# A change to a kernel

A Trainium2 kernel in raw Bass. Each change is traced through the code before it is run; then its result is given, and at the end why.

## The inputs

From the reference program:

~~~python
kernel_name = 'mk_prb_d2_jaxref_r8_12c26e'
~~~

The reference program's inputs, by name, type and shape:

~~~text
L0_attn_x: float32 [16, 512, 128]
L0_attn_W_qkv: float32 [384, 128]
L0_attn_W_o: float32 [128, 128]
L0_ffn_W1: float32 [512, 128]
L0_ffn_b1: float32 [512]
L0_ffn_W2: float32 [128, 512]
L0_ffn_b2: float32 [128]
L1_attn_ln_w: float32 [4, 128]
L1_attn_ln_b: float32 [4, 128]
L1_attn_log_dt: float32 [4, 128]
L1_attn_A_re_log: float32 [4, 128, 32]
L1_attn_A_im: float32 [4, 128, 32]
L1_attn_C_re: float32 [4, 128, 32]
L1_attn_C_im: float32 [4, 128, 32]
L1_attn_D_skip: float32 [4, 128]
L1_attn_W_out: float32 [4, 256, 128]
L1_attn_b_out: float32 [4, 256]
L1_ffn_router_w: float32 [128, 8]
L1_ffn_router_b: float32 [8]
L1_ffn_expert_w: float32 [8, 128, 128]
L1_ffn_expert_b: float32 [8, 128]
~~~

## The kernel

This version passes the check below. Parts that the changes do not touch are left out, as marked.

~~~python
import math
from contextlib import ExitStack
import numpy as np
import concourse.bass as bass
from concourse import mybir
FP32 = mybir.dt.float32
BF16 = mybir.dt.bfloat16
ALU = mybir.AluOpType
ACT = mybir.ActivationFunctionType
AX = mybir.AxisListType
B, S, D = 16, 512, 128
P = 128
C = S // P
# ... lines 14 to 18 left out
NL, NM = 4, 32
# ... lines 20 to 57 left out
        for m, at in enumerate((low, high)):
# ... lines 59 to 78 left out
    first = by4_sin
# ... lines 80 to 93 left out
def at(n, per, k):
    return n * per + k
def attention(nc, io, x1_dram, NB=B):
# ... lines 97 to 101 left out
    def sem(name):
        return ctx.enter_context(nc.semaphore(name))
    with ctx:
# ... lines 105 to 119 left out
        stats = sb("stats", [P, C, 6])
        mv = sb("mv", [P, C, 2])
        rstd = sb("rstd", [P, C])
# ... lines 123 to 244 left out
        def _(sp):
            class Sync:
                def before(self):
# ... lines 248 to 254 left out
                    sp.dma_start(qs[ROW_POS:ROW_POS + 12, 0], io["pos_q"]).then_inc(even_pos, 16)
                    sp.dma_start(ks[ROW_POS:ROW_POS + 12, 0], io["pos_k"]).then_inc(even_pos, 16)
                def load_x(self, n, par):
                    sp.dma_start(x_sb[:, par], io["x"][n].rearrange("(c p) d -> p c d", p=P)).then_inc(x_loaded, 16)
# ... lines 259 to 264 left out
                def pre(self, n):
# ... lines 266 to 268 left out
                    sp.dma_start(qs[ROW_POS:ROW_POS + 12, 1], io["pos_q"]).then_inc(odd_pos, 16)
                    sp.dma_start(ks[ROW_POS:ROW_POS + 12, 1], io["pos_k"]).then_inc(odd_pos, 16)
# ... lines 271 to 296 left out
        def _(pool):
            class Pool:
# ... lines 299 to 304 left out
                def low(self, n, which):
                    pool.wait_ge(qk_mid, at(n, 2, which + 1))
                    nc.gpsimd.tensor_tensor(parts[:, which, 2, :], rest[:, which, :], parts[:, which, 1, :],
                                            ALU.subtract).then_inc(qk_split, 1)
                def rstd(self, n):
                    pool.wait_ge(ln_eps, at(n, 1, 1))
                    nc.gpsimd.tensor_tensor(rstd[:, :], rstd[:, :], minus_half[:, :], ALU.pow).then_inc(ln_rstd, 1)
# ... lines 312 to 404 left out
        def _(dve):
            class Vector:
# ... lines 407 to 428 left out
                def layer_norm(self, n, par):
                    dve.wait_ge(x_loaded, at(n, 16, 16))
                    for c in range(C):
                        nc.vector.bn_stats(stats[:, c, :], x_sb[:, par, c, :]).then_inc(ln_stat, 1)
                    dve.wait_ge(ln_stat, at(n, C, C))
                    dve.nop(nofuse=True)
                    for c in range(C):
                        nc.vector.bn_aggr(mv[:, c, :], stats[:, c, :]).then_inc(ln_mv, 1)
                    dve.wait_ge(ln_mv, at(n, C, C))
                    nc.vector.tensor_scalar(rstd[:, :], mv[:, :, 1], EPS, None, ALU.add).then_inc(ln_eps, 1)
                def apply_norm(self, n, par):
                    dve.wait_ge(ln_rstd, at(n, 1, 1))
                    for c in range(C):
                        nc.vector.tensor_scalar(xn[:, c, :], x_sb[:, par, c, :], mv[:, c, 0:1], rstd[:, c:c + 1],
                                                ALU.subtract, ALU.mult).then_inc(ln_done, 1)
                def rest(self, n, which):
                    dve.wait_ge(qk_high, at(n, 2, which + 1))
                    nc.vector.tensor_tensor(rest[:, which, :], misc_ps[:, :], parts[:, which, 0, :], ALU.subtract).then_inc(qk_rest, 1)
# ... lines 447 to 455 left out
                def slot(self, n, par, front, back, nxt):
                    for g in range(G):
                        pm, pk = pv_unit(n, g)
                        for kind, i in unit_steps(g, front, back, nxt):
# ... lines 460 to 469 left out
                            if kind == "mrow":
# ... lines 471 to 477 left out
                                nc.vector.scalar_tensor_tensor(mrow[:, k % 2, 1, :], misc_ps[0:HG * C, 0:P], -1.0,
                                                               mrow[:, k % 2, 0, :], ALU.mult, ALU.subtract).then_inc(mrow_taken, 1)
# ... lines 480 to 503 left out
                            if kind == "ffn2":
                                dve.wait_ge(ffn2_put, at(n, 1, 1))
                                nc.vector.tensor_tensor(xr[:, par], misc_ps[:, :].rearrange("p (c d) -> p c d", c=C),
                                                        x_sb[:, par], ALU.add).then_inc(ffn2_taken, 1)
                            if kind == "out":
# ... lines 509 to 511 left out
                                nc.vector.tensor_tensor(x1[:, :, :], misc_ps[:, :].rearrange("p (c d) -> p c d", c=C),
                                                        xr[:, 1 - par], ALU.add).then_inc(out_taken, 1)
# ... lines 514 to 650 left out
def conv_kernels(nc, io, k_dram, kf, bias_y):
# ... lines 652 to 656 left out
    def sem(name):
        return ctx.enter_context(nc.semaphore(name))
# ... lines 659 to 665 left out
    with ctx:
        par = sb("par", [P, 5, LP, D])
# ... lines 668 to 709 left out
        def _(sp):
            for i in range(5):
                sp.dma_start(par[:, i], io["s4d_par"][:, i]).then_inc(k_loaded, 16)
            sp.dma_start(phase[:, :], io["phase"]).then_inc(k_loaded, 16)
            sp.dma_start(steps[:, :], io["steps"].partition_broadcast(P)).then_inc(k_loaded, 16)
            sp.dma_start(ident2[:, :], io["ident"]).then_inc(t_loaded, 16)
            sp.dma_start(skip[:, :], io["D_skipT"]).then_inc(t_loaded, 16)
            sp.dma_start(bias[:, :], io["ln_bT"]).then_inc(t_loaded, 16)
            sp.dma_start(kdft[:, :, :], io["kdft"]).then_inc(t_loaded, 16)
            sp.dma_start(prefix[:, :, :], io["prefix"]).then_inc(t_loaded, 16)
            sp.dma_start(w_bc[:, :, :], io["ln_w"].partition_broadcast(P)).then_inc(t_loaded, 16)
            for lp in range(LP):
                sp.wait_ge(k_taken, (lp + 1) * QN)
                for lay in (2 * lp, 2 * lp + 1):
                    for i in range(4):
                        dst = k_dram[lay].rearrange("(g i) (a b) -> i a g b", i=4, b=NB_)[i]
                        sp.dma_start(dst, k_out[32 * i:32 * i + 32, lay]).then_inc(k_stored, 16)
# ... lines 727 to 731 left out
        def _(dve):
# ... lines 733 to 748 left out
            p_ = lambda i: par[:, i].rearrange("p a b -> p (a b)")
            DT, X, Y, TH, R, SN, SH, EM, ER, EI, T1, T2, T3 = (f(i) for i in range(13))
            def angles(ci):
                lp, q = chunks[ci]
                hs = slice(lp * D + q * QW, lp * D + (q + 1) * QW)
                for kind, width, unit, out, done in (("v", NB_, 1.0, r_v, v_angles), ("u", NA, float(NB_), r_u, u_angles)):
# ... lines 755 to 760 left out
                    if kind == "v":
                        ts(a, a, phase[:, 0:1], None, ALU.add)
                        if ci >= 2:
                            dve.wait_ge(v_ready, ci - 1)
                    ts(t, a, MAGIC, None, ALU.add)
                    do(nc.vector.scalar_tensor_tensor(r, t, -MAGIC, a, ALU.add, ALU.subtract), done)
            def u_table(ci):
# ... lines 768 to 771 left out
                do(nc.vector.scalar_tensor_tensor(w3(r_u), w3(r_u), -0.5, EM[:, hs].unsqueeze(2).to_broadcast([P, QW, NA]),
                                                  ALU.add, ALU.mult))
                dve.wait_ge(sine_part, ci + 1)
                tt(r_u[:, ci % 2], r_u[:, ci % 2], s_u[:, ci % 2], ALU.add)
# ... lines 776 to 782 left out
            tt(Y, p_(2), DT, ALU.mult)
            do(nc.vector.scalar_tensor_tensor(X, p_(1), -1.0, DT, ALU.mult, ALU.mult), x_ready)
            ts(T1, Y, 1 / TWO_PI, None, ALU.mult)
            ts(T1, T1, MAGIC, -MAGIC, ALU.add, ALU.add)
            do(nc.vector.scalar_tensor_tensor(R, T1, -C1, Y, ALU.mult, ALU.add))
            do(nc.vector.scalar_tensor_tensor(R, T1, -C2, R, ALU.mult, ALU.add))
            do(nc.vector.scalar_tensor_tensor(R, T1, -C3, R, ALU.mult, ALU.add))
# ... lines 790 to 794 left out
            ts(T1, TH, -1.0, 1.0, ALU.mult, ALU.add)
# ... lines 796 to 798 left out
            ts(T1, T2, 1.0, None, ALU.add)
            tt(ER, EM, T1, ALU.mult)
            tt(ER, ER, T2, ALU.add)
            do(nc.vector.scalar_tensor_tensor(EI, EM, 1.0, SN, ALU.add, ALU.mult))
            tt(T1, p_(1), p_(1), ALU.mult)
            tt(T2, p_(2), p_(2), ALU.mult)
            tt(T1, T1, T2, ALU.add)
            do(nc.vector.reciprocal(T1, T1))
            tt(T2, ER, p_(1), ALU.mult)
            tt(R, EI, p_(2), ALU.mult)
            tt(T2, R, T2, ALU.subtract)
            tt(T2, T2, T1, ALU.mult)
            tt(R, EI, p_(1), ALU.mult)
            tt(SN, ER, p_(2), ALU.mult)
            do(nc.vector.scalar_tensor_tensor(R, R, -1.0, SN, ALU.mult, ALU.subtract))
            tt(R, R, T1, ALU.mult)
            tt(SN, p_(3), T2, ALU.mult)
            tt(SH, p_(4), R, ALU.mult)
            tt(SN, SN, SH, ALU.subtract)
            ts(SN, SN, phase[:, 1:2], 2.0, ALU.mult, ALU.mult)
            tt(ER, p_(3), R, ALU.mult)
            tt(EI, p_(4), T2, ALU.mult)
            tt(ER, ER, EI, ALU.add)
            ts(ER, ER, -2.0, None, ALU.mult)
            ts(T1, ER, phase[:, 3:4], None, ALU.mult)
            do(nc.vector.scalar_tensor_tensor(EM, SN, phase[:, 2:3], T1, ALU.mult, ALU.add))
            ts(T1, ER, phase[:, 4:5], None, ALU.mult)
            do(nc.vector.scalar_tensor_tensor(TH, SN, phase[:, 5:6], T1, ALU.mult, ALU.add), coef_ready)
# ... lines 827 to 831 left out
            for lay in range(NL):
                dve.wait_ge(f_taken, F_BANKS * (lay // 2 + 1))
                w12 = w_bc[:, lay, :].unsqueeze(1).to_broadcast([P, 12, D])
                nc.vector.tensor_tensor(kf[:, lay], kf[:, lay], w12, ALU.mult).then_inc(weighted, 1)
# ... lines 836 to 853 left out
        def _(act):
# ... lines 855 to 860 left out
            nc.scalar.activation(f(3), f(1), ACT.Tanh, scale=0.5).then_inc(act_small, 1)
            act.wait_ge(angle_ready, 1)
            nc.scalar.activation(f(5), f(4), ACT.Sin).then_inc(act_small, 1)
            nc.scalar.activation(f(6), f(4), ACT.Sin, scale=0.5).then_inc(act_small, 1)
            for b in range(NB_):
                last = nc.scalar.activation(ex_v[:, :, b], f(1), ACT.Exp, scale=float(b))
            last.then_inc(ex_ready, 1)
            for a in range(NA):
                last = nc.scalar.activation(ex_u[:, :, a], f(1), ACT.Exp, scale=float(NB_ * a))
            last.then_inc(ex_ready, 1)
            def sines(ci):
                act.wait_ge(v_angles, ci + 1)
                nc.scalar.activation(r_v[:, ci % 2], r_v[:, ci % 2], ACT.Sin, scale=-2 * PI).then_inc(v_sine, 1)
# ... lines 874 to 876 left out
                nc.scalar.activation(s_u[:, ci % 2], r_u[:, ci % 2], ACT.Sin, scale=-2 * PI).then_inc(u_sine, 1)
                nc.scalar.activation(r_u[:, ci % 2], r_u[:, ci % 2], ACT.Sin, scale=PI).then_inc(half_sine, 1)
# ... lines 879 to 889 left out
            def finish(lp):
                act.wait_ge(t_loaded, 16 * 6)
                act.wait_ge(k_back, 16 * (lp + 1))
                for l2 in range(2):
                    last = nc.scalar.activation(k_hl[:, l2, 0:1], k_hl[:, l2, 0:1], ACT.Identity, bias=skip[:, 2 * lp + l2:2 * lp + l2 + 1])
                last.then_inc(skip_in, 1)
                act.wait_ge(tr_put, lp + 1)
                nc.scalar.activation(k_lh[:, :, :, :].rearrange("p c l d -> p l c d"),
                                     t_ps[:, :, :].rearrange("p l (c d) -> p l c d", c=C), ACT.Copy).then_inc(tr_taken, 1)
            def take_transform(lp, banks):
                pair = slice(2 * lp, 2 * lp + 2)
                for j in banks:
# ... lines 902 to 904 left out
                    last = nc.scalar.activation(kf[:, pair, 2 * j:2 * j + n, :], src, ACT.Copy)
                    if j < 2:
                        last = nc.scalar.activation(kf[:, pair, 8 + max(1, 2 * j):10 + 2 * j, :], src[:, :, 1 - j:2, :], ACT.Copy)
                    last.then_inc(f_taken, 1)
            def take_bias(lp):
                for l2 in range(2):
                    act.wait_ge(b_put, 2 * lp + l2 + 1)
                    nc.scalar.activation(bias_y[:, 2 * lp + l2, :], t_ps[:, l2, :], ACT.Copy,
                                         scale=bias[:, 2 * lp + l2:2 * lp + l2 + 1]).then_inc(b_taken, 1)
# ... lines 914 to 918 left out
            finish(0)
# ... lines 920 to 925 left out
            for lp in range(1, LP):
                finish(lp)
# ... lines 928 to 930 left out
        def _(pe):
# ... lines 932 to 976 left out
            transform(0, (2, 3, 4))
            bias_sums(0)
            for lp in range(1, LP):
# ... lines 980 to 988 stand in the diff
    def pb(name, shape, dt=FP32):
        return ctx.enter_context(nc.psum_tensor(name, shape, dt))
    def sem(name):
        return ctx.enter_context(nc.semaphore(name))
    with ctx:
# ... lines 994 to 1011 left out
        st2 = sb("st2", [P, NS, C, 6])
# ... lines 1013 to 1021 left out
        xh = sb("xh", [P, C, D])
# ... lines 1023 to 1027 left out
        q_sb = sb("q_sb", [P, HALF])
        sym = sb("sym", [P, 2, 2, D])
        yT = sb("yT", [P, S])
        yb = sb("yb", [P, S])
        yg = sb("yg", [P, S])
        th = sb("th", [P, C, D])
        gt = sb("gt", [P, C, D])
# ... lines 1035 to 1040 left out
        y_ps = [pb(f"y_ps{i}", [P, S]) for i in range(2)]
        w_ps = pb("w_ps", [P, C, 2 * D])
        s_loaded, s_setup, s_chain = sem("s_loaded"), sem("s_setup"), sem("s_chain")
        bias_setup = sem("bias_setup")
        bias_loaded, bias_rows, ew_loaded, dft_loaded = sem("bias_loaded"), sem("bias_rows"), sem("ew_loaded"), sem("dft_loaded")
        acc_in = [sem(f"acc_in{i}") for i in range(NS)]
        m_stat, m_mv, m_eps, m_pow, m_rstd, h_ready = (sem(n) for n in ("m_stat", "m_mv", "m_eps", "m_pow", "m_rstd", "h_ready"))
        xmT_put, xmT_taken, lg_put, lg_taken = sem("xmT_put"), sem("xmT_taken"), sem("lg_put"), sem("lg_taken")
# ... lines 1049 to 1055 stand in the diff
        gates_ready = sem("gates_ready")
        scaled, part_step, part_done, mixed = sem("scaled"), sem("part_step"), sem("part_done"), sem("mixed")
        res_done, out_stored = sem("res_done"), [sem(f"out_stored{i}") for i in range(2)]
        N_K = NS * NL
        E_DVE = E // 2
        def turn(handle, grp, k):
            handle.grp = grp
# ... lines 1063 to 1087 stand in the diff
            return (s - back) % NS
        def layer(lay, s, back):
            return lay + (s - back) // NS
        block = ctx.enter_context(nc.Block())
        def groups(handle, eng):
            handle.before()
            group(handle, eng, 0, True)
# ... lines 1095 to 1101 stand in the diff
            class Sync:
                def before(self):
                    self.load_batch(0, 0)
                    sp.dma_start(bias_f[:, :], io["biases"]).then_inc(bias_loaded, 16)
                    for dst, src in ((ident3[:, :], io["ident"]), (rw[:, :], io["router_w"]), (rb[:, :], io["router_b"].unsqueeze(0)),
                                     (rev[:, :, :], io["rev"].partition_broadcast(P))):
                        sp.dma_start(dst, src).then_inc(s_loaded, 16)
                    sp.dma_start(ew[:, :], io["EW"]).then_inc(ew_loaded, 16)
# ... lines 1110 to 1114 left out
                    for dst, src in ((wout[:, :, :], io["WoutT"]), (dft[:, :, :], io["dft"]), (idft[:, :, :], io["idft"])):
                        sp.dma_start(dst, src).then_inc(dft_loaded, 16)
                def load_batch(self, n, s):
                    sp.dma_start(xin[:, s, 0:2], x1_dram[n, 0:HALF].rearrange("(c p) d -> p c d", p=P)).then_inc(acc_in[s], 16)
                    sp.dma_start(xin[:, s, 2], x1_dram[n, 3 * P:4 * P]).then_inc(acc_in[s], 16)
# ... lines 1120 to 1125 stand in the diff
                        n = grp * NS + s
                        sp.wait_ge(res_done, at(n, 1, 1))
                        sp.dma_start(out_dram[n, 0:HALF].rearrange("(c p) d -> p c d", p=P), res[:, s % 2, 0:2]).then_inc(out_stored[s % 2], 16)
                        sp.dma_start(out_dram[n, 3 * P:4 * P], res[:, s % 2, 2]).then_inc(out_stored[s % 2], 16)
                        sp.dma_start(out_dram[n, 2 * P:3 * P], res[:, s % 2, 3]).then_inc(out_stored[s % 2], 16)
            sync = Sync()
# ... lines 1132 to 1138 stand in the diff
            for s in range(2):
                sp.wait_ge(out_stored[s], 48 * NS * NG // 2)
        @block.gpsimd
        def _(pool):
            class Pool:
# ... lines 1144 to 1148 left out
                def rstd(self, n, par, eps, power, done):
                    pool.wait_ge(eps, at(n, 1, 1))
                    pool.nop(nofuse=True)
                    nc.gpsimd.tensor_tensor(rs2[:, par], var2[:, par], mhalf[:, :], ALU.pow).then_inc(power, 1)
                    pool.wait_ge(power, at(n, 1, 1))
                    nc.gpsimd.tensor_tensor(mrs[:, par], mneg[:, par], rs2[:, par], ALU.mult).then_inc(done, 1)
                def sum_scaled(self, n, s, chunks):
                    for c in chunks:
                        pool.wait_ge(scaled, at(n, C, c + 1))
                        z = scaled_z[:, c % 2]
                        nc.gpsimd.tensor_tensor(z[:, 0:2], z[:, 0:2], z[:, 2:4], ALU.add).then_inc(part_step, 1)
                        pool.wait_ge(part_step, at(n, C, c + 1))
                        nc.gpsimd.tensor_tensor(part[:, c], z[:, 0], z[:, 1], ALU.add).then_inc(part_done, 1)
                    if C - 1 in chunks:
                        pool.wait_ge(part_done, at(n, C, C))
                        pool.wait_ge(summed, at(n, 1, 1))
                        nc.gpsimd.tensor_tensor(acc[:, s], acc[:, s], part[:, :, :], ALU.add).then_inc(mixed, 1)
                def start(self, grp, first):
# ... lines 1167 to 1197 stand in the diff
            class Scalar:
                def before(self):
                    pass
                def normalise(self, src, dst, n, par, rstd, done):
                    act.wait_ge(rstd, at(n, 1, 1))
                    for c in range(C):
                        last = nc.scalar.activation(dst[:, c, :], src[:, c, :], ACT.Identity, bias=mrs[:, par, c:c + 1],
                                                    scale=rs2[:, par, c:c + 1])
                    last.then_inc(done, 1)
                def scale(self, n, par, first, chunks):
                    for c in chunks:
# ... lines 1209 to 1212 left out
                        for e in range(E_DVE, E):
                            last = nc.scalar.activation(scaled_z[:, c % 2, e - E_DVE], z_ps[c % 2][:, e * D:(e + 1) * D], ACT.Copy,
                                                        scale=gates[:, par, c, e:e + 1])
                        last.then_inc(scaled, 1)
                def normalised(self, grp, s, first):
                    act.wait_ge(acc_in[s], at(grp, 48, 48))
                    if not first:
                        act.wait_ge(res_done, at(grp, NS, s - NS + 1))
                    self.normalise(xin[:, s], h[:, s], grp * NS + s, s, m_rstd, h_ready)
                def start(self, grp, first):
                    pass
                def step(self, grp, s, first, chunks):
                    n = grp * NS + s
                    if s == 0:
                        self.normalised(grp, 0, first)
                    if s >= 2:
                        self.scale(n - 2, s % 2, first and s == 2, chunks)
                    if 1 <= s <= NS:
                        act.wait_ge(lg_taken, at(n, 1, 0))
                        nc.scalar.activation(lg[:, 1], lg[:, 0], ACT.Tanh, scale=0.5).then_inc(r_tanh, 1)
                    if s < NS:
                        act.wait_ge(xmT_put, at(n, 1, 1))
                        if not (first and s < 2):
                            act.wait_ge(ex_put, at(n, C, -C))
# ... lines 1237 to 1265 stand in the diff
            class Vector:
                def before(self):
                    linked = [0]
                    def link(ins):
# ... lines 1270 to 1275 left out
                    link(nc.vector.tensor_tensor(bias_rest[:, 0], bias_f[:, :], bias_parts[:, 0], ALU.subtract))
                    link(nc.vector.tensor_copy(bias_parts[:, 1], bias_rest[:, 0]))
                    link(nc.vector.tensor_tensor(bias_rest[:, 1], bias_rest[:, 0], bias_parts[:, 1], ALU.subtract))
                    nc.vector.tensor_copy(bias_parts[:, 2], bias_rest[:, 1]).then_inc(bias_setup, 1)
                    dve.wait_ge(s_loaded, 16 * 4)
                def stats(self, src, n, par, stat, mv, eps):
# ... lines 1282 to 1287 stand in the diff
                        last = nc.vector.bn_aggr(mv2[:, par, c, :], st2[:, par, c, :])
                    last.then_inc(mv, 1)
                    dve.wait_ge(mv, at(n, 1, 1))
                    nc.vector.tensor_scalar(mneg[:, par], mv2[:, par, :, 0], -1.0, None, ALU.mult)
                    nc.vector.tensor_scalar(var2[:, par], mv2[:, par, :, 1], EPS, None, ALU.add).then_inc(eps, 1)
                def route(self, n, par):
                    step = [0]
                    STEPS = 9
                    def link(ins):
                        step[0] += 1
                        ins.then_inc(r_step, 1)
                        dve.wait_ge(r_step, at(n, STEPS, step[0]))
# ... lines 1300 to 1302 left out
                    link(nc.vector.tensor_reduce(lmx[:, 0], y_ps[1][:, 0:C * E].rearrange("p (c e) -> p c e", c=C), AX.X, ALU.max))
                    nc.vector.tensor_tensor(L[0], y_ps[1][:, 0:C * E].rearrange("p (c e) -> p c e", c=C), bc(lmx[:, 0]),
                                            ALU.subtract).then_inc(lg_taken, 1)
# ... lines 1306 to 1310 left out
                    link(nc.vector.tensor_scalar(L[4], L[1], -1.0, 1.0, ALU.mult, ALU.add))
                    link(nc.vector.reciprocal(L[5], L[4]))
                    link(nc.vector.scalar_tensor_tensor(L[6], L[1], 1.0, L[5], ALU.add, ALU.mult))
                    link(nc.vector.tensor_reduce(lmx[:, 2], L[6], AX.X, ALU.add))
                    link(nc.vector.reciprocal(lmx[:, 3], lmx[:, 2]))
                    nc.vector.tensor_tensor(gates[:, par], L[3], bc(lmx[:, 3]), ALU.mult).then_inc(gates_ready, 1)
                def choose(self, n, s, chunks):
                    dve.wait_ge(gates_ready, at(n, 1, 1))
                    for c in chunks:
                        dve.wait_ge(ex_put, at(n, C, c + 1))
                        for e in range(E_DVE):
# ... lines 1322 to 1327 left out
                            else:
                                dst = acc[:, s, c, :] if e % 2 == 0 else odd[:, c, :]
                                ins = nc.vector.scalar_tensor_tensor(dst, src, gate, xin[:, s, c, :] if e == 0 else dst, ALU.mult, ALU.add)
                            ins.then_inc(sel, 1)
                    if C - 1 in chunks:
                        dve.wait_ge(sel, at(n, C * E_DVE, C * E_DVE))
                        nc.vector.tensor_tensor(acc[:, s], acc[:, s], odd[:, :, :], ALU.add).then_inc(summed, 1)
                def statistics(self, grp, s):
                    n = grp * NS + s
                    dve.wait_ge(acc_in[s], at(grp, 48, 48))
                    self.stats(xin[:, s], n, s, m_stat, m_mv, m_eps)
                def start(self, grp, first):
                    self.statistics(grp, 0)
# ... lines 1341 to 1365 stand in the diff
                        zc, zs = z_ps[cur][:, 0:S], z_ps[cur][:, S:2 * S]
                        a1, bb, a2 = (kf[:, ly, 4 * i:4 * i + 4, :].rearrange("p c d -> p (c d)") for i in range(3))
# ... lines 1368 to 1391 stand in the diff
                        if not (isinstance(n, int) and n < 1):
# ... lines 1393 to 1405 stand in the diff
                        dve.wait_ge(out_stored[s % 2], at(self.grp, 48 * NS // 2, 48 * (i // 2)))
                    nc.vector.tensor_tensor(res[:, s % 2], acc[:, s], h[:, s], ALU.add).then_inc(res_done, 1)
            groups(Vector(), dve)
        @block.tensor
        def _(pe):
            mm = nc.tensor.matmul
            class Tensor:
                def before(self):
                    pe.wait_ge(s_setup, 3)
                    pe.wait_ge(s_loaded, 16 * 4)
                def transpose(self, n, s, grp, first):
                    pe.wait_ge(h_ready, at(n, 1, 1))
# ... lines 1418 to 1424 stand in the diff
                def logits(self, n, s, grp, first):
                    pe.wait_ge(xmT_taken, at(n, 1, 1))
# ... lines 1427 to 1433 stand in the diff
                    last.then_inc(lg_put, 1)
                def experts(self, n, s, c, grp, first):
                    if c >= 2 or not (first and s == 0):
# ... lines 1437 to 1441 left out
                    if s == 0 and c < 2 and not first:
                        pe.wait_ge(prod_c, at(grp, N_K, c - 1))
# ... lines 1444 to 1451 left out
                def step(self, grp, s, first, chunks):
                    n = grp * NS + s
                    if s == 1:
                        self.logits(n - 1, 0, grp, first)
                    if s < NS:
                        self.transpose(n, s, grp, first)
                    if 1 <= s <= NS:
                        for c in range(C):
                            self.experts(n - 1, s - 1, c, grp, first)
                            if c == 1 and s < NS:
                                self.logits(n, s, grp, first)
                    if s == NS and first:
                        pe.wait_ge(dft_loaded, 48)
                def turn(self, n, s, lay, k):
                    if live(k, 0):
                        cur = s % 2
                        pe.wait_ge(fold2_done, at(n, 1, 1))
                        if k is not None and k < 2:
                            pe.wait_ge(sel, at(self.grp, NS * C * E_DVE, (NS * C + k - 1) * E_DVE))
                            pe.wait_ge(scaled, at(self.grp, NS * C, NS * C + k - 1))
                            pe.wait_ge(lg_taken, at(self.grp, NS, NS))
                        if not (isinstance(n, int) and n < 2):
                            pe.wait_ge(prod_c, at(n, 1, -1))
                        ss, sd, ds, dd = (fold2[:, cur, i, j] for i in range(2) for j in range(2))
                        rows = [[(0, ss)], [(1, sd)], [(2, ds), (4, dd)], [(3, ds), (5, dd)],
                                [(6, dd)], [(7, ds)], [(8, ss), (10, sd)], [(9, ss), (11, sd)]]
                        for col, terms in enumerate(rows):
                            for i, (block_, src) in enumerate(terms):
# ... lines 1480 to 1491 stand in the diff
                                      bias3[0:96, 0:NL * 2 * D].rearrange("p (l o) -> p l o", l=NL)[:, ly, :], start=False, stop=True)
                        last.then_inc(w_put, 1)
                    if live(k, 1):
# ... lines 1495 to 1501 stand in the diff
                            for i, (block_, src, f) in enumerate(terms):
                                last = mm(y_ps[stream(s, 1) % 2][:, col * P:(col + 1) * P], src[:, f * P:(f + 1) * P],
                                          idft[:, block_, :], start=i == 0, stop=i == 2)
                        last.then_inc(inv_put, 1)
            groups(Tensor(), pe)
def program(nc, io, out):
    x1_dram = nc.dram_tensor("x1_scratch", (B, S, D), FP32, kind="Internal").ap()
    k_dram = nc.dram_tensor("k_scratch", (NL, D, S), FP32, kind="Internal").ap()
    with nc.sbuf_tensor("kf", [P, NL, 12, D], FP32) as kf, nc.sbuf_tensor("bias_y", [P, NL, S], FP32) as bias_y:
        conv_kernels(nc, io, k_dram, kf, bias_y)
        attention(nc, io, x1_dram)
        s4d_and_experts(nc, io, x1_dram, out, kf, bias_y)
def kernel(**inputs):
# ... lines 1515 to 1540 left out
    io = {k[3:]: nc.dram_tensor(k, v.shape, _mybir.dt.from_np(v.dtype), kind="ExternalInput").ap() for k, v in arrays.items()}
    out = nc.dram_tensor("out", (B, S, D), _mybir.dt.float32, kind="ExternalOutput").ap()
    program(nc, io, out)
# ... lines 1544 to 1547 left out
~~~

## The check

Each version is built for the chip and then run in the instruction-level simulator with its race detector on. The run must end, and the outputs must be finite and agree with the reference within bounds. A version can fail by a data race, a semaphore race, a deadlock, NaN or inf, wrong values, a read of memory that it has not written, or a refusal by the build. The simulator fills memory that was never written with NaN and refuses most reads of bytes that still belong to an earlier tile.

## Change 1, to the kernel above

~~~diff
--- before.py
+++ after.py
@@ -980,9 +980,9 @@
                 transpose(lp)
                 transform(lp, range(F_BANKS))
                 bias_sums(lp)
-def s4d_and_experts(nc, io, x1_dram, out_dram, kf, bias_y, NG=B // 4):
+def s4d_and_experts(nc, io, x1_dram, out_dram, kf, bias_y, NG=B // 8):
     ctx = ExitStack()
-    NS = 4
+    NS = 8
     HALF = S // 2
     def sb(name, shape, dt=FP32):
         return ctx.enter_context(nc.sbuf_tensor(name, shape, dt))
@@ -1049,7 +1049,7 @@
         r_step, r_tanh, ex_put, sel, summed = sem("r_step"), sem("r_tanh"), sem("ex_put"), sem("sel"), sem("summed")
         l_stat, l_mv, l_eps, l_pow, l_rstd, xh_done = (sem(n) for n in ("l_stat", "l_mv", "l_eps", "l_pow", "l_rstd", "xh_done"))
         fwd_put, prod_s, prod_c, yc_done, ys_done = sem("fwd_put"), sem("prod_s"), sem("prod_c"), sem("yc_done"), sem("ys_done")
-        fold2_done, inv_put, q_done, pq_done, yb_done, gelu_done = (sem(n) for n in ("fold2_done", "inv_put", "q_done", "pq_done",
+        fold2_done, inv_put, q_done, yT_done, yb_done, gelu_done = (sem(n) for n in ("fold2_done", "inv_put", "q_done", "yT_done",
                                                                                   "yb_done", "gelu_done"))
         fold1_done, sym_done = sem("fold1_done"), sem("sym_done")
         w_put, th_done, g_done, gated = sem("w_put"), sem("th_done"), sem("g_done"), sem("gated")
@@ -1063,25 +1063,30 @@
             handle.turn(grp * N_K + k, k % NS, k // NS, k)
         def group(handle, eng, grp, first):
             handle.start(grp, first)
-            if not first:
-                turn(handle, grp - 1, N_K)
-            handle.step(grp, 0, first, range(C))
-            if not first:
-                turn(handle, grp - 1, N_K + 1)
-            for s in range(1, NS):
+            for s in range(NS):
+                if not first and s < 2:
+                    turn(handle, grp - 1, N_K + s)
+                if not first and s == 2:
+                    turn(handle, grp - 1, N_K + 2)
+                    turn(handle, grp - 1, N_K + 3)
+                if s == NS - 1:
+                    turn(handle, grp, -4)
                 handle.step(grp, s, first, range(C))
+            turn(handle, grp, -3)
+            handle.step(grp, NS, first, range(C))
             turn(handle, grp, -2)
-            handle.step(grp, NS, first, range(C))
             handle.step(grp, NS + 1, first, range(C // 2))
             turn(handle, grp, -1)
             handle.step(grp, NS + 1, first, range(C // 2, C))
-            for k in range(NS - 2):
+            for k in range(NS - 4):
                 turn(handle, grp, k)
             with eng.Fori(1, NL) as lay:
-                for k in range(-2, NS - 2):
+                for k in range(-4, NS - 4):
                     handle.turn(grp * N_K + lay * NS + k, k % NS, lay + k // NS, None)
-            for k in range(N_K - 2, N_K):
+            for k in range(N_K - 4, N_K):
                 turn(handle, grp, k)
+        def ahead(s):
+            return (2, 3) if s == 1 else (s + 2,) if 2 <= s < NS - 2 else ()
         def live(k, back):
             return k is None or 0 <= k - back < N_K
         def stream(s, back):
@@ -1095,7 +1100,7 @@
             if NG > 1:
                 with eng.Fori(1, NG) as grp:
                     group(handle, eng, grp, False)
-            for k in (N_K, N_K + 1):
+            for k in range(N_K, N_K + 4):
                 turn(handle, NG - 1, k)
         @block.sync
         def _(sp):
@@ -1120,6 +1125,7 @@
                     sp.dma_start(xin[:, s, 3], x1_dram[n, 2 * P:3 * P]).then_inc(acc_in[s], 16)
                 def load(self, grp):
                     for s in range(NS):
+                        sp.wait_ge(summed, at(grp, NS, s + 1 - NS))
                         self.load_batch(grp * NS + s, s)
                 def store(self, grp):
                     for s in range(NS):
@@ -1132,7 +1138,6 @@
             sync.before()
             if NG > 1:
                 with sp.Fori(0, NG - 1) as grp:
-                    sp.wait_ge(summed, at(grp, NS, NS))
                     sync.load(grp + 1)
                     sync.store(grp)
             sync.store(NG - 1)
@@ -1167,31 +1172,34 @@
                     for i in (0, 1):
                         self.rstd(grp * NS + i, i, m_eps, m_pow, m_rstd)
                 def step(self, grp, s, first, chunks):
-                    if s == 1:
-                        for i in (2, 3):
-                            self.rstd(grp * NS + i, i, m_eps, m_pow, m_rstd)
+                    for i in ahead(s):
+                        self.rstd(grp * NS + i, i, m_eps, m_pow, m_rstd)
                     if s >= 2:
                         self.sum_scaled(grp * NS + s - 2, s - 2, chunks)
                 def turn(self, n, s, lay, k):
-                    if live(k, 2):
-                        pool.wait_ge(pq_done, at(n, 1, -1))
-                        if not (isinstance(n, int) and n < 3):
-                            pool.wait_ge(gelu_done, at(n, 1, -2))
-                        pool.nop(nofuse=True)
-                        nc.gpsimd.tensor_tensor(yb[:, :], yT[:, :], bias_y[:, layer(lay, s, 2), :], ALU.add).then_inc(yb_done, 1)
                     if live(k, 1):
                         pool.wait_ge(prod_s, at(n, 1, 0))
                         if not (isinstance(n, int) and n < 2):
                             pool.wait_ge(inv_put, at(n, 1, -1))
                         nc.gpsimd.tensor_tensor(ys[:, :], pr[:, 0], pr[:, 1], ALU.add).then_inc(ys_done, 1)
-                    if live(k, -1):
-                        pool.wait_ge(xh_done, at(n, 1, 2))
-                        if not (isinstance(n, int) and n < 0):
-                            pool.wait_ge(fold2_done, at(n, 1, 1))
+                    if live(k, 2):
+                        pool.wait_ge(sym_done, at(n, 1, -1))
+                        y4 = yT[:, :].rearrange("p (c t) -> p c t", c=C)
+                        nc.gpsimd.tensor_tensor(y4[:, 0:2], sym[:, :, 0], sym[:, :, 1], ALU.add)
+                        nc.gpsimd.tensor_tensor(y4[:, 2:4], sym[:, :, 0], sym[:, :, 1], ALU.subtract).then_inc(yT_done, 1)
+                        pool.wait_ge(yT_done, at(n, 1, -1))
+                        if not (isinstance(n, int) and n < 3):
+                            pool.wait_ge(gelu_done, at(n, 1, -2))
+                        pool.nop(nofuse=True)
+                        nc.gpsimd.tensor_tensor(yb[:, :], yT[:, :], bias_y[:, layer(lay, s, 2), :], ALU.add).then_inc(yb_done, 1)
+                    if live(k, -2):
+                        pool.wait_ge(xh_done, at(n, 1, 3))
+                        if not (isinstance(n, int) and n < -1):
+                            pool.wait_ge(fold2_done, at(n, 1, 2))
                         nc.gpsimd.tensor_tensor(fold1[:, 0], xh[:, 0:2], xh[:, 2:4], ALU.add)
                         nc.gpsimd.tensor_tensor(fold1[:, 1], xh[:, 0:2], xh[:, 2:4], ALU.subtract).then_inc(fold1_done, 1)
-                    if live(k, -2):
-                        self.rstd(n + 2, stream(s, -2), l_eps, l_pow, l_rstd)
+                    if live(k, -4):
+                        self.rstd(n + 4, stream(s, -4), l_eps, l_pow, l_rstd)
             groups(Pool(), pool)
         @block.scalar
         def _(act):
@@ -1237,29 +1245,29 @@
                         nc.scalar.activation(xmT[:, s % 2], y_ps[0][:, :], ACT.Copy).then_inc(xmT_taken, 1)
                     if s == 0:
                         self.normalised(grp, 1, first)
-                    if s == 1:
-                        self.normalised(grp, 2, first)
-                        self.normalised(grp, 3, first)
+                    for i in ahead(s):
+                        self.normalised(grp, i, first)
                 def turn(self, n, s, lay, k):
                     if live(k, 2):
                         act.wait_ge(inv_put, at(n, 1, -1))
                         if not (isinstance(n, int) and n < 3):
-                            act.wait_ge(pq_done, at(n, 1, -2))
+                            act.wait_ge(sym_done, at(n, 1, -2))
                         nc.scalar.activation(q_sb[:, :], y_ps[stream(s, 2) % 2][:, HALF:S], ACT.Copy).then_inc(q_done, 1)
+                    if live(k, -2):
+                        if not (isinstance(n, int) and n < -1):
+                            act.wait_ge(fold1_done, at(n, 1, 2))
+                        s1 = stream(s, -2)
+                        self.normalise(h[:, s1], xh, n + 2, s1, l_rstd, xh_done)
+                    if live(k, 3):
+                        act.wait_ge(w_put, at(n, 1, -2))
+                        if not (isinstance(n, int) and n < 4):
+                            act.wait_ge(g_done, at(n, 1, -3))
+                        nc.scalar.activation(th[:, :, :], w_ps[:, :, D:2 * D], ACT.Tanh, scale=0.5).then_inc(th_done, 1)
+                    if live(k, 2):
                         act.wait_ge(yb_done, at(n, 1, -1))
                         if not (isinstance(n, int) and n < 3):
                             act.wait_ge(w_put, at(n, 1, -2))
                         nc.scalar.activation(yg[:, :], yb[:, :], ACT.Gelu_apprx_tanh).then_inc(gelu_done, 1)
-                    if live(k, -1):
-                        if not (isinstance(n, int) and n < 0):
-                            act.wait_ge(fold1_done, at(n, 1, 1))
-                        s1 = stream(s, -1)
-                        self.normalise(h[:, s1], xh, n + 1, s1, l_rstd, xh_done)
-                    if live(k, 2):
-                        act.wait_ge(w_put, at(n, 1, -1))
-                        if not (isinstance(n, int) and n < 3):
-                            act.wait_ge(g_done, at(n, 1, -2))
-                        nc.scalar.activation(th[:, :, :], w_ps[:, :, D:2 * D], ACT.Tanh, scale=0.5).then_inc(th_done, 1)
             groups(Scalar(), act)
         @block.vector
         def _(dve):
@@ -1282,6 +1290,8 @@
                     for c in range(C):
                         last = nc.vector.bn_stats(st2[:, par, c, :], src[:, c, :])
                     last.then_inc(stat, 1)
+                    self.moments(n, par, stat, mv, eps)
+                def moments(self, n, par, stat, mv, eps):
                     dve.wait_ge(stat, at(n, 1, 1))
                     dve.nop(nofuse=True)
                     for c in range(C):
@@ -1341,25 +1351,18 @@
                     self.statistics(grp, 1)
                 def step(self, grp, s, first, chunks):
                     n = grp * NS + s
-                    if s == 1:
-                        self.statistics(grp, 2)
-                        self.statistics(grp, 3)
+                    for i in ahead(s):
+                        self.statistics(grp, i)
                     if s >= 2:
                         self.choose(n - 2, s - 2, chunks)
                     if 1 <= s <= NS:
                         self.route(n - 1, (s - 1) % 2)
                 def turn(self, n, s, lay, k):
-                    if live(k, 2):
-                        dve.wait_ge(q_done, at(n, 1, -1))
-                        if not (isinstance(n, int) and n < 3):
-                            dve.wait_ge(yb_done, at(n, 1, -2))
-                        p_ = y_ps[stream(s, 2) % 2][:, 0:HALF]
-                        nc.vector.tensor_tensor(sym[:, 0].rearrange("p a d -> p (a d)"), p_, q_sb[:, :], ALU.add)
-                        nc.vector.tensor_tensor(sym[:, 1].rearrange("p a d -> p (a d)"), p_, q_sb[:, :], ALU.subtract).then_inc(sym_done, 1)
-                        dve.wait_ge(sym_done, at(n, 1, -1))
-                        y4 = yT[:, :].rearrange("p (c t) -> p c t", c=C)
-                        nc.vector.tensor_tensor(y4[:, 0:2], sym[:, :, 0], sym[:, :, 1], ALU.add)
-                        nc.vector.tensor_tensor(y4[:, 2:4], sym[:, :, 0], sym[:, :, 1], ALU.subtract).then_inc(pq_done, 1)
+                    if live(k, 4):
+                        s4 = stream(s, 4)
+                        dve.wait_ge(th_done, at(n, 1, -3))
+                        nc.vector.scalar_tensor_tensor(gt[:, :, :], th[:, :, :], 1.0, w_ps[:, :, 0:D], ALU.add,
+                                                       ALU.mult).then_inc(g_done, 1)
                     if live(k, 1):
                         ly = layer(lay, s, 1)
                         cur = stream(s, 1) % 2
@@ -1368,24 +1371,39 @@
                         dve.wait_ge(fwd_put, at(n, 1, 0))
                         if not (isinstance(n, int) and n < 2):
                             dve.wait_ge(ys_done, at(n, 1, -1))
-                            dve.wait_ge(inv_put, at(n, 1, -1))
                         nc.vector.tensor_tensor(pr[:, 0], zc, bb, ALU.mult)
                         nc.vector.tensor_tensor(pr[:, 1], zs, a2, ALU.mult).then_inc(prod_s, 1)
+                    if live(k, 4):
+                        dve.wait_ge(g_done, at(n, 1, -3))
+                        nc.vector.scalar_tensor_tensor(h[:, s4], gt[:, :, :], 0.5, h[:, s4], ALU.mult, ALU.add).then_inc(gated, 1)
+                    if live(k, 1):
                         nc.vector.tensor_tensor(pr[:, 2], zc, a1, ALU.mult)
                         nc.vector.tensor_tensor(pr[:, 3], zs, bb, ALU.mult).then_inc(prod_c, 1)
+                    if live(k, 2):
+                        dve.wait_ge(q_done, at(n, 1, -1))
+                        if not (isinstance(n, int) and n < 3):
+                            dve.wait_ge(yT_done, at(n, 1, -2))
+                        p_ = y_ps[stream(s, 2) % 2][:, 0:HALF]
+                        nc.vector.tensor_tensor(sym[:, 0].rearrange("p a d -> p (a d)"), p_, q_sb[:, :], ALU.add)
+                        nc.vector.tensor_tensor(sym[:, 1].rearrange("p a d -> p (a d)"), p_, q_sb[:, :], ALU.subtract).then_inc(sym_done, 1)
+                    if live(k, 1):
                         dve.wait_ge(prod_c, at(n, 1, 0))
+                        if not (isinstance(n, int) and n < 2):
+                            dve.wait_ge(inv_put, at(n, 1, -1))
                         nc.vector.tensor_tensor(yc[:, :], pr[:, 2], pr[:, 3], ALU.subtract).then_inc(yc_done, 1)
-                    if live(k, 2):
-                        s2 = stream(s, 2)
-                        dve.wait_ge(th_done, at(n, 1, -1))
-                        nc.vector.scalar_tensor_tensor(gt[:, :, :], th[:, :, :], 1.0, w_ps[:, :, 0:D], ALU.add,
-                                                       ALU.mult).then_inc(g_done, 1)
-                        dve.wait_ge(g_done, at(n, 1, -1))
-                        nc.vector.scalar_tensor_tensor(h[:, s2], gt[:, :, :], 0.5, h[:, s2], ALU.mult, ALU.add).then_inc(gated, 1)
-                        if k is not None and k - 2 >= N_K - NS:
-                            dve.wait_ge(gated, at(n, 1, -1))
-                            dve.wait_ge(mixed, at(self.grp, NS, NS))
-                            self.finish(s2, k - 2 - (N_K - NS))
+                    if k is not None and N_K - NS <= k - 4 < N_K:
+                        dve.wait_ge(gated, at(n, 1, -3))
+                        dve.wait_ge(mixed, at(self.grp, NS, NS))
+                        self.finish(s4, k - 4 - (N_K - NS))
+                    if live(k, -4):
+                        s4 = stream(s, -4)
+                        if k == -4:
+                            dve.wait_ge(h_ready, at(self.grp, NS, NS))
+                        if k is None or k >= 4:
+                            dve.wait_ge(gated, at(n, 1, -3))
+                        for c in range(C):
+                            last = nc.vector.bn_stats(st2[:, s4, c, :], h[:, s4, c, :])
+                        last.then_inc(l_stat, 1)
                     if live(k, -1):
                         cur = stream(s, -1) % 2
                         dve.wait_ge(fold1_done, at(n, 1, 2))
@@ -1393,13 +1411,8 @@
                             dve.wait_ge(fwd_put, at(n, 1, 0))
                         nc.vector.tensor_tensor(fold2[:, cur, :, 0], fold1[:, :, 0], fold1[:, :, 1], ALU.add)
                         nc.vector.tensor_tensor(fold2[:, cur, :, 1], fold1[:, :, 0], fold1[:, :, 1], ALU.subtract).then_inc(fold2_done, 1)
-                    if live(k, -2):
-                        s2 = stream(s, -2)
-                        if k == -2:
-                            dve.wait_ge(h_ready, at(self.grp, NS, NS))
-                        if k is None or k >= 2:
-                            dve.wait_ge(gated, at(n, 1, -1))
-                        self.stats(h[:, s2], n + 2, s2, l_stat, l_mv, l_eps)
+                    if live(k, -4):
+                        self.moments(n + 4, s4, l_stat, l_mv, l_eps)
                 def finish(self, s, i):
                     m = self.grp * NS + i
                     if not (isinstance(m, int) and m < 2):
@@ -1418,7 +1431,7 @@
                     if not (first and s == 0):
                         pe.wait_ge(xmT_taken, at(n, 1, 0))
                     if s == 0 and not first:
-                        pe.wait_ge(pq_done, at(grp, N_K, -1))
+                        pe.wait_ge(sym_done, at(grp, N_K, -1))
                     for c in range(C):
                         last = nc.tensor.transpose(y_ps[0][:, c * P:(c + 1) * P], h[:, s, c, :], ident3[:, :])
                     last.then_inc(xmT_put, 1)
@@ -1427,7 +1440,7 @@
                     if not (first and s == 0):
                         pe.wait_ge(lg_taken, at(n, 1, 0))
                     if s == 0 and not first:
-                        pe.wait_ge(pq_done, at(grp, N_K, 0))
+                        pe.wait_ge(sym_done, at(grp, N_K, 0))
                     for c in range(C):
                         mm(y_ps[1][:, c * E:(c + 1) * E], xmT[:, s % 2, c * P:(c + 1) * P], rw[:, :], start=True, stop=False)
                         last = mm(y_ps[1][:, c * E:(c + 1) * E], onesf[0:1, :], rb[0:1, :], start=False, stop=True)
@@ -1480,12 +1493,12 @@
                                 last = mm(z_ps[cur][:, col * P:(col + 1) * P], dft[:, block_, :], src,
                                           start=i == 0, stop=i == len(terms) - 1)
                         last.then_inc(fwd_put, 1)
-                    if live(k, 2):
-                        ly = layer(lay, s, 2)
-                        pe.wait_ge(gelu_done, at(n, 1, -1))
-                        if not (isinstance(n, int) and n < 3):
-                            pe.wait_ge(g_done, at(n, 1, -2))
-                            pe.wait_ge(th_done, at(n, 1, -2))
+                    if live(k, 3):
+                        ly = layer(lay, s, 3)
+                        pe.wait_ge(gelu_done, at(n, 1, -2))
+                        if not (isinstance(n, int) and n < 4):
+                            pe.wait_ge(g_done, at(n, 1, -3))
+                            pe.wait_ge(th_done, at(n, 1, -3))
                         for c in range(C):
                             mm(w_ps[:, c, :], yg[:, c * P:(c + 1) * P], wout[:, ly, :], start=True, stop=False)
                             last = mm(w_ps[:, c, :], ones3[0:96, :],
@@ -1495,7 +1508,7 @@
                         pe.wait_ge(yc_done, at(n, 1, 0))
                         pe.wait_ge(ys_done, at(n, 1, 0))
                         if not (isinstance(n, int) and n < 3):
-                            pe.wait_ge(pq_done, at(n, 1, -2))
+                            pe.wait_ge(sym_done, at(n, 1, -2))
                         parts_ = [[(0, yc, 0), (8, ys, 2), (9, ys, 3)], [(7, ys, 1), (2, yc, 2), (3, yc, 3)],
                                   [(1, yc, 1), (10, ys, 2), (11, ys, 3)], [(6, ys, 0), (4, yc, 2), (5, yc, 3)]]
                         for col, terms in enumerate(parts_):
~~~

### Trace

1. The diff, in its order.
 - NG becomes `B // 8` = 2 and NS becomes 8, so N_K = 32. `xin`, `h`, `acc`, `st2` and `acc_in` scale with NS.
 - Semaphore `pq_done` becomes `yT_done`.
 - `group`: tail turns N_K..N_K+3 sit before steps 0, 1, 2 and 2. Turns -4..-1 are spread around steps 7, 8 and 9. `ahead` is new.
 - The tail after the last group has four turns.
 - SP: `load` waits on `summed` per stream.
 - Pool: makes `yT` from `sym`; `fold1` moves to back -2, `rstd` to back -4.
 - ACT: `th` at back 3, gelu at back 2, `xh` at back -2.
 - DVE: `stats` splits off `moments`; gating goes to back 4, bn_stats to back -4, and `inv_put` is waited on before `yc`.
 - PE: y_ps waits use `sym_done`; the w_ps product goes to back 3.

2. Space. `xin`, `h` and `acc` each gain 4 x 2048 B = 8 KiB per partition, roughly 24 KiB plus small statistics. The total cannot be formed because declarations are left out. PSUM does not scale: `y_ps` takes 2 banks, `w_ps` (4096 B) 2, and two `z_ps` of 4096 B take 4, which makes 8 as before.

3. Turn indices. Explicit k = -4..3, then Fori lay 1..3 with k = -4..3 gives 4..27, then 28..31, then tails 32..35. `live(None, ...)` is always true. In the Fori, k-4 >= 0 and k+4 <= 31, so every part is valid. `s4` is set as (s-4)%8 and (s+4)%8, which are equal, so `finish(s4, ...)` and `moments` name the right slot. `finish` runs for k = 28..35, all outside the Fori.

4. Is Pool moving `yT` safe? Pool writes `y4` after `sym_done` >= n-1, which stream n-2 gives. DVE rewrites `sym` after `yT_done` >= n-2, stream n-3. `yb` waits for `yT_done` n-1 and `gelu_done` n-2. All operands are SBUF, legal for GpSimd, which the Trainium skill's PSUM page bars only from PSUM. At n = 3 the wait is `yT_done` >= 1, met by Pool turn 2. Closed.

5. Is `w_ps` protected? PE turn n writes stream n-3 after `g_done` and `th_done` n-3, i.e. stream n-4. At n = 4 that is 1. ACT `th` waits `w_put` n-2 and `g_done` n-3. DVE gating of stream n-4 waits `th_done` n-3. No two engines share the banks unordered. `y_ps`: PE stream n-1 waits `sym_done` n-2, same parity, and ACT's q copy precedes `sym` by `q_done`. Closed.

6. Does moving the `inv_put` wait below the products expose `pr` or `yc`? `pr[0:2]` is guarded by `ys_done` n-1, `yc` by `inv_put` n-1. The rewrite of `pr[2]` and `pr[3]` follows the previous `yc` on DVE, and waits on `g_done` or the `l_stat` increment, both issued after that `yc`, stand between. Closed.

7. Folding: ACT `xh` at turn n waits `fold1_done` n+2 (Pool turn n-1). Pool `fold1` waits `xh_done` n+3 and `fold2_done` n+2 (DVE turn n). DVE waits `fold1_done` n+2. At n = -1 the values are 1, 2, 1 and 1. No cycle within a steady turn.

8. First group: turn -4 on DVE needs `h_ready` >= 8. `ahead(5)` = (7,), so DVE, Pool and ACT handle stream 7 in step 5, before it. At steps 8 and 9, PE `experts` for stream 7 needs DVE `choose` in step 9. Between lie DVE turns -3 and -2, which need only ACT and Pool work already reachable. The first group runs through.

9. SP: `load(1)` waits `summed` >= s+1. The `summed` of a stream comes after its DVE reads of `xin`, and after ACT's read through `h_ready`, the transposes and `ex_put`. The final wait is 48*8*2//2 = 384, four stores of 48 in each of two groups per parity. Closed.

10. Second group, grp = 1, first = False. The orders on each queue are: turn 32, step 0, turn 33, step 1, turn 34, turn 35, step 2. Can the tail drain in this order? Follow stream 31 (n = 32+31 base in the earlier group, count 32).
 - DVE turn 35, back 4: `dve.wait_ge(th_done, at(n, 1, -3))` with n = 35 gives 32.
 - ACT raises `th_done` to 32 in turn 34 (back 3), after `act.wait_ge(w_put, at(n, 1, -2))` = 32.
 - PE raises `w_put` to 32 in turn 34, under `if live(k, 3)`.
 - On PE, turn 34 is issued after step 1.

11. PE step 1 with s = 1 runs `for c in range(C): self.experts(n - 1, s - 1, c, grp, first)`, stream 0, chunks 0..3. Only two `z_ps` tensors exist, used as `z_ps[c % 2]`. Chunks 0 and 1 wait for `prod_c` 31 and 32, which DVE turn 32 gives. Chunk 2 reuses `z_ps[0]`, so it has to follow the consumers of chunk 0. The guard `if c >= 2 or not (first and s == 0):` holds that wait. Its body is left out; the matching lines in PE `turn` wait on `sel` and `scaled`.

12. Who consumes chunk 0 of stream 0? DVE: `if s >= 2: self.choose(n - 2, s - 2, chunks)`, so in step 2. ACT: `self.scale(n - 2, ...)`, also only in step 2. DVE step 2 stands behind turn 35, and ACT step 2 behind turn 34.

13. Does the loop close? PE step 1, chunk 2, waits for `sel` and `scaled` of chunk 0. DVE is held in turn 35 for `th_done` 32. ACT is held in turn 34 for `w_put` 32. PE would issue that product only after step 1. In fact ACT alone closes a cycle with PE: its `scale` cannot start before `w_put` 32. Earlier turns give no way out: PE turn 33 yields `w_put` 31 only. The old order put both tail turns before step 1, so its last w product was queued ahead of the experts.

14. Weighing. Buffers, counts and slots hold in group 0 and in steady turns. The cycle of steps 10 to 13 depends only on in-order queues, is independent of timing, and is reached since NG = 2 runs the Fori once with first = False. If the unseen guard body did not wait, chunk 2 would overwrite `z_ps[0]` unread instead, but the guard and its condition point to the wait. The forecast is a hang early in the second group.

Verdict before the run: it deadlocks (chance of passing: 4 in 100).

### Result

The version deadlocked.

~~~text
DeadlockException: Deadlock detected!
simulate(): machine quiescent with 7 timeline(s) still parked — deadlock:
  Core 0: ACT waits for PE, PE waits for DVE, DVE waits for ACT.
  The program has branches, so an instruction said to be still to come may never run.
  Core 0: ACT is stuck at I-8552 (EventSemaphore, just before kernel.py:1265): w_put (Sem229) is 31 and must be >= 32. PE I-12528 (Matmult, kernel.py:1504) adds 1 on each pass of its loop, and PE is stuck in that loop at I-12604; 18 more instructions would add to it.
  Core 0: PE is stuck at I-12604 (EventSemaphore, just before kernel.py:1459): sel (Sem208) is 128 and must be >= 132. DVE I-10431 (TensorScalarPtr, kernel.py:1340) would add 1, but comes 16 instructions after I-10408, where DVE is stuck; 127 more instructions would add to it.
  Core 0: DVE is stuck at I-10408 (TensorScalarPtr, kernel.py:1364): th_done (Sem230) is 31 and must be >= 32. ACT I-8502 (Activation, kernel.py:1265) adds 1 on each pass of its loop, and ACT is stuck in that loop at I-8552; 18 more instructions would add to it.
  Core 0: PL is stuck at I-7402 (EventSemaphore, just before kernel.py:1157): m_eps (Sem197) is 12 and must be >= 13. DVE I-10300 (TensorScalarPtr, kernel.py:1302) adds 1 on each pass of its loop, and DVE is stuck in that loop at I-10408; 7 more instructions would add to it.
  Core 0: SP is stuck at I-6787 (DMACopy, kernel.py:1134): res_done (Sem238) is 7 and must be >= 8. DVE I-10335 (TensorTensor, kernel.py:1420) adds 1 on each pass of its loop, and DVE is stuck in that loop at I-10408; 11 more instructions would add to it.
~~~

## Trying a fix

Steps 10 to 13 found it: ACT in turn 34 needs `w_put` 32 (has 31), DVE in turn 35 needs `th_done` 32, PE in step 1 needs `sel` 132 (has 128). Turn 34 has to precede step 1 on every queue; turn 35 may stay before step 2.

~~~diff
--- before.py
+++ after.py
@@ -1067,7 +1067,6 @@
                 if not first and s < 2:
                     turn(handle, grp - 1, N_K + s)
-                if not first and s == 2:
-                    turn(handle, grp - 1, N_K + 2)
-                    turn(handle, grp - 1, N_K + 3)
+                if not first and s in (1, 2):
+                    turn(handle, grp - 1, N_K + 1 + s)
                 if s == NS - 1:
                     turn(handle, grp, -4)
~~~

PE turn 34 now waits for `gelu_done` 32 from ACT turn 33 and `g_done` 31 from DVE turn 34, neither behind an expert chunk. `w_put` 32 then frees `th_done` 32, turn 35 and `choose`. No count, buffer or queue order within a turn changes, and the final tail has no steps. The rest of the second group has not yet run and could hide a race, but its waits recount well, so a pass is likely. Chance of passing: 89 in 100.

The patched version passed the check.

The pass confirms that the second group drains. The patch cures the cycle and gives up only issuing turn 34 after step 1. It was not run on a chip. The cause's "on every queue" is too wide: PE needs that order before chunk 2, and DVE needs it because PE turn 34 waits for `g_done` 31, while `route` in DVE's step 1 reads logits that PE puts only in step 1 (the wait for them is in left-out lines). By the printed lines, ACT's turn 34 could stay behind step 1 (not run), and Pool's issues nothing.

## Why change 1 failed

The deciding rule is that a wait cannot be met by work queued behind it in a cycle of in-order queues; the order comes from the code, the cycle from the message. Before the change, `turn(handle, grp - 1, N_K + 1)`, the last tail turn, stood ahead of step 1. A chip would hang too (not run): the Trainium skill's debugging page lists unsatisfiable waits as a cause of hangs.

The trace in hindsight. The forecast was right, and steps 10, 12 and 13 decided it with step 11's wait on chunk 2.

Step 10's "n = 32+31 base in the earlier group" is false: `turn` receives `grp * N_K + k` with the earlier group's number 0, so n is 34 or 35.

Step 11's "31 and 32, which DVE turn 32 gives" is false for 31: DVE turn 31 brings `prod_c` to 31 and turn 32 brings it to 32.

Step 8 puts DVE turns -3 and -2 between steps 8 and 9 and has them need ACT and Pool work. Turn -3 stands before step 8, and both turns wait only on DVE's own `l_stat` and `l_mv`, so the conclusion of that step holds.

The chunk 2 wait in steps 11 and 13 rested on a left-out body; the message confirms it for `sel`, which settles step 14's doubt about the guard. Step 13's "ACT alone closes a cycle with PE" needs a `scaled` wait that neither the message nor the printed lines show there.

Step 2's total was never formed, but the version built.

To carry over. When pipeline tail turns are interleaved with the next group's steps, list each engine's queue and check that the last product feeding the tail is issued before any step that reuses a buffer whose consumers stand behind that tail.
